# A change to a kernel

A Trainium2 kernel in raw Bass. Each change is traced through the code before it is run; then its result is given, and at the end why.

## The inputs

From the reference program:

~~~python
kernel_name = 'mk_recurrent_d1_jaxref_r2_9564ea'
_drawn_inputs = setup_inputs
def setup_inputs(seed: int=0):
    np.random.seed(seed)
    _w = jnp.asarray
    def _L0_attn_setup():
        import jax, jax.numpy as jnp
        import numpy as np
        D_MODEL = 1024
        N_HEADS = 16
        HEAD_DIM = D_MODEL // N_HEADS
        SCALE = HEAD_DIM ** (-0.5)
        key = jax.random.key(seed)
        ks = jax.random.split(key, 9)
        B, L, D = (4, 2048, D_MODEL)
        s = 1.0 / np.sqrt(D)
        inp = {'x': jax.random.normal(ks[0], (B, L, D), dtype=jnp.float32)}
        inp['Wq'] = jax.random.normal(ks[1], (D, D), dtype=jnp.float32) * s
        inp['bq'] = jnp.zeros((D,), dtype=jnp.float32)
        inp['Wk'] = jax.random.normal(ks[2], (D, D), dtype=jnp.float32) * s
        inp['bk'] = jnp.zeros((D,), dtype=jnp.float32)
        inp['Wv'] = jax.random.normal(ks[3], (D, D), dtype=jnp.float32) * s
        inp['bv'] = jnp.zeros((D,), dtype=jnp.float32)
        inp['Wo'] = jax.random.normal(ks[4], (D, D), dtype=jnp.float32) * s
        inp['bo'] = jnp.zeros((D,), dtype=jnp.float32)
        return inp
    _L0_attn_in = _L0_attn_setup()
    def _L0_ffn_setup():
        import jax, jax.numpy as jnp
        import numpy as np
        E = 8
        K = 2
        CAP = 256
        H = 1024
        F = 4096
        key = jax.random.key(seed)
        ks = jax.random.split(key, 6)
        inp = {'hidden_states': jax.random.normal(ks[0], (2, 512, H), jnp.float32), 'router_w': jax.random.normal(ks[1], (E, H), jnp.float32) * (0.01 / np.sqrt(H)), 'w1': jax.random.normal(ks[2], (F, H), jnp.float32) * (1.0 / np.sqrt(H)), 'b1': jax.random.normal(ks[3], (F,), jnp.float32) * 0.01, 'w2': jax.random.normal(ks[4], (H, F), jnp.float32) * (1.0 / np.sqrt(F)), 'b2': jax.random.normal(ks[5], (H,), jnp.float32) * 0.01}
        return inp
    _L0_ffn_in = _L0_ffn_setup()
    _d = {'L0_attn_x': _L0_attn_in['x'], 'L0_attn_Wq': _L0_attn_in['Wq'], 'L0_attn_bq': _L0_attn_in['bq'], 'L0_attn_Wk': _L0_attn_in['Wk'], 'L0_attn_bk': _L0_attn_in['bk'], 'L0_attn_Wv': _L0_attn_in['Wv'], 'L0_attn_bv': _L0_attn_in['bv'], 'L0_attn_Wo': _L0_attn_in['Wo'], 'L0_attn_bo': _L0_attn_in['bo'], 'L0_ffn_router_w': _L0_ffn_in['router_w'], 'L0_ffn_w1': _L0_ffn_in['w1'], 'L0_ffn_b1': _L0_ffn_in['b1'], 'L0_ffn_w2': _L0_ffn_in['w2'], 'L0_ffn_b2': _L0_ffn_in['b2']}
    _x0 = _d['L0_attn_x']
    _d['L0_attn_x'] = jax.random.normal(jax.random.fold_in(jax.random.key(seed), 1), (4, 1024, 1024), dtype=_x0.dtype)
    del _x0
    return _d
def setup_inputs(seed=0):
    import zlib
    import numpy as np
    out = dict(_drawn_inputs(seed))
    spreads = {'L0_attn_bq': (0.0, 0.432),
     'L0_attn_bk': (0.0, 0.333),
     'L0_attn_bv': (0.0, 0.1),
     'L0_attn_bo': (0.0, 2.0)}
    factors = {'L0_ffn_b1': 8.0, 'L0_ffn_b2': 8.0}
    for name, (base, spread) in spreads.items():
        noise = np.random.default_rng([zlib.crc32(name.encode()), seed]).standard_normal(out[name].shape)
        drawn = base * np.exp(spread * noise) if base else spread * noise
        out[name] = jnp.asarray(drawn.astype(out[name].dtype))
    for name, factor in factors.items():
        out[name] = (out[name] * factor).astype(out[name].dtype)
    return out
~~~

## The kernel

This version passes the check below. Parts that the changes do not touch are left out, as marked.

~~~python
from contextlib import ExitStack
import numpy as np
import concourse.bass as bass
from concourse import mybir
F32 = mybir.dt.float32
F16 = mybir.dt.float16
I32 = mybir.dt.int32
U32 = mybir.dt.uint32
ALU = mybir.AluOpType
ACT = mybir.ActivationFunctionType
AX = mybir.AxisListType
ds = bass.ds
P = 128
TOKENS, D, F = 4096, 1024, 4096
SEQ = 1024
EXPERTS, TOPK, CAPACITY = 8, 2, 256
# ... lines 17 to 19 left out
TILES = TOKENS // P
TOKEN_BLOCKS = TOKENS // 512
SEQ_TILES = SEQ // P
CH = D // P
SLOTS = EXPERTS * CAPACITY
SLOT_TILES = SLOTS // P
BLOCK = 512
BLOCKS = SLOTS // BLOCK
WIDE = SLOTS + P
# ... lines 29 to 40 left out
HI, LO = 0, 1
# ... lines 42 to 46 left out
A_NAMES = ("11", "12", "S2", "S1", "S4", "S3", "22")
# ... lines 48 to 50 left out
DOWN_INTO = (C11, C11, C21, C22, C12, C22, C21)
DOWN_STARTS = (True, True, False, False, False, True, False)
class Chain:
    def __init__(self, eng, sem, base=0):
        self.eng, self.sem, self.base, self.n = eng, sem, base, 0
# ... lines 56 to 58 left out
    def wait(self):
        self.eng.wait_ge(self.sem, self.base + self.n)
# ... lines 61 to 63 left out
def apart(eng):
    eng.nop(nofuse=True)
def build(nc, x, x_t, w_kv, router, w_up, w_down, b_k, b_v, b_q, b_o, b_1, b_2, out):
# ... lines 67 to 69 left out
    xop_dram = nc.dram_tensor("xop_dram", (7, P, 2, 4, BLOCK), F16, kind="Internal").ap()
    xraw_dram = nc.dram_tensor("xraw_dram", (2, P, 2, 4, 2 * BLOCK), F16, kind="Internal").ap()
    up_dram = nc.dram_tensor("up_dram", (2 * GROUPS, 7, P, 2, BLOCK), F16, kind="Internal").ap()
    up_sums = nc.dram_tensor("up_sums", (2 * GROUPS, P, 4, BLOCK), F32, kind="Internal").ap()
    down_sums = nc.dram_tensor("down_sums", (GROUPS, P, 4, 2 * BLOCK), F32, kind="Internal").ap()
# ... lines 75 to 77 left out
    with ExitStack() as ctx:
        def sb(name, shape, dt):
            return ctx.enter_context(nc.sbuf_tensor(name, shape, dt))
        def sem(name):
            return ctx.enter_context(nc.semaphore(name))
        arena = sb("arena", [P, 33 * 1024], F32)
        xnT = sb("xnT", [P, 2, CH, WIDE], F16)
# ... lines 85 to 89 left out
        x_hl = [part(2 + u, 1).bitcast(F16).rearrange("p (h d) -> p h d", h=2) for u in range(2)]
        xT = [part(4 + u, 1).bitcast(F16).rearrange("p (h c t) -> p h c t", h=2, c=CH) for u in range(2)]
        k_raw, k_exp, v_raw = part(6, 1), part(7, 1), part(8, 1)
        kv_hl = part(9, 1).bitcast(F16).rearrange("p (h e) -> p h e", h=2)
# ... lines 94 to 99 left out
        spare = sb("spare", [P, BLOCK], F32)
# ... lines 101 to 120 left out
        X_NAMES = list(X_AT)
# ... lines 122 to 128 left out
        UP_AT = {"11": 0, "12": 1, "22": 2, "S1": 0, "S4": 1, "S2": 2, "S3": 3}
# ... lines 130 to 136 left out
        def stored(eng, units):
            for u in range(3):
                last = [i for i in range(units) if i % 3 == u][-1:]
# ... lines 140 to 168 left out
        iota_i = xnT_f[:, 1024 * CH + 4 * N4 + 1100:1024 * CH + 4 * N4 + 1100 + P].bitcast(I32)
        ones_f = xnT_f[:, 1024 * CH + 4 * N4 + 1300:1024 * CH + 4 * N4 + 1300 + P]
# ... lines 171 to 173 left out
        xt_in = [xnT_f[:, 4 * 1024 * u:4 * 1024 * (u + 1)].rearrange("p (c t) -> p c t", c=CH) for u in range(2)]
        kv_stage = [xnT_f[:, 13824 + 1024 * c:13824 + 1024 * (c + 1)] for c in range(3)] + [part(n, 1) for n in (10, 11, 14, 15)]
        kv_first = part(16, 1).bitcast(F16).rearrange("p (h e) -> p h e", h=2)
        x_hl_third = part(14, 1).bitcast(F16).rearrange("p (h d) -> p h d", h=2)
        ident = sb("ident", [P, P], F16)
        nident = sb("nident", [P, P], F16)
# ... lines 180 to 186 stand in the diff
        rw_sum = sb("rw_sum", [P, EXPERTS], F32)
        routing = sb("routing", [P, 2 * TILES * EXPERTS + 2 * TOPK * TILES], F32)
# ... lines 189 to 193 left out
        bq_c = sb("bq_c", [P, CH], F32)
        b1_c = sb("b1_c", [P, F // P], F32)
        zero_c = sb("zero_c", [P, 1], F16)
        nothing = part(16, 1)[:, 0:BLOCK // 2]
        rw_in = table(0, "p (c e) -> p c e", c=CH, e=EXPERTS)
# ... lines 199 to 208 left out
        rank_kept = sb("rank_kept", [P, TILES + 2], F32)
# ... lines 210 to 217 left out
        bank = [ctx.enter_context(nc.psum_tensor(f"pair{i}", [P, 2 * BLOCK], F32)) for i in range(4)]
# ... lines 219 to 221 left out
        const_ready = sem("const_ready")
# ... lines 223 to 237 left out
        front_done, front_read = sem("front_done"), sem("front_read")
        sum_loaded, sum_stored = [sem(f"sum_loaded{u}") for u in range(3)], [sem(f"sum_stored{u}") for u in range(3)]
        sum_made, root_step = sem("sum_made"), sem("root_step")
# ... lines 241 to 247 stand in the diff
        win_ready, win_stored = sem("win_ready"), sem("win_stored")
        tail_stored = sem("tail_stored")
        x_filled = sem("x_filled")
# ... lines 251 to 334 left out
        def scores(u):
            return bank[2][:, u * BLOCK:(u + 1) * BLOCK]
        def by_token(u):
            n = (BLOCK // P) * (EXPERTS + 1)
            return bank[3][:, u * BLOCK:u * BLOCK + n].rearrange("p (t e) -> p t e", e=EXPERTS + 1)
        TRANSPOSED, KEPT = ((bank[0], bank[1]), (bank[0], bank[0]), (bank[0], bank[0])), (bank[2], bank[3])
        def turned(t, h):
            return 2 * t + h + 1
        def kept_in(t, h):
            return 6 + 2 * t + h + 1
        def split_ready(eng, q):
# ... lines 346 to 356 stand in the diff
                if b >= 2:
                    sp.wait_ge(scores_done if half else xt_half, b - 1)
                c = slice(CH // 2 * half, CH // 2 * (half + 1))
# ... lines 360 to 365 left out
            def load_x(t):
                if t >= 2:
                    sp.wait_ge(kxlo_ready, t - 1)
# ... lines 369 to 402 left out
            pairs = sp.value_load(loops_i[0:1, 0:1], min_val=3, max_val=TILES // 2)
# ... lines 404 to 407 left out
            with sp.Fori(0, tails) as n:
                at_n = nc.s_assert_within(kept + n * P, 0, SLOTS)
                apart(sp)
                sp.dma_start(win_dram[:, :, ds(at_n, P)], no_sums.unsqueeze(1).to_broadcast((P, CH, P)))\
                  .then_inc(tail_stored, 16)
            sp.wait_ge(tail_stored, 16 * tails + 16)
            apart(sp)
            def load_next(t, u):
                sp.wait_ge(kxlo_ready, t + 1)
                apart(sp)
                sp.dma_start(x_in[u], x_tiles[(t + 2) % TILES]).then_inc(kx_loaded[u], 16)
            def store_sums(t, u):
                at = sp.value_load(start_i[0:1, ds(t, 1)], min_val=0, max_val=SLOTS)
                sp.wait_ge(win_ready, t + 2)
# ... lines 422 to 435 stand in the diff
                if a >= US:
                    b = a - US
# ... lines 438 to 440 left out
                src = (up_sums if name[0] == "S" else w_up)[k, :, UP_AT[name], :]
                sp.dma_start(up_at(a), src).then_inc(up_loaded[a % US], 16)
            def load_down_op(d):
# ... lines 444 to 449 left out
                src = (down_sums[n] if name[0] == "T" else w_down[n].rearrange("p (b c) n -> p b (c n)", b=4))
                sp.dma_start(down_stage[d % DS], src[:, DOWN_AT[name], :]).then_inc(down_loaded[d % DS], 16)
# ... lines 452 to 464 left out
            def load_row(src):
                sp.dma_start(b_row, src.to_broadcast((P, D))).then_inc(row_loaded, 16)
# ... lines 467 to 475 left out
                for i in tiles:
                    sp.dma_start(fs(i, half), s_dram[HALF_TILES * half + i]).then_inc(fs_loaded[i], 16)
# ... lines 478 to 492 stand in the diff
            save_up(0, range(7))
            def save_x_sum(i, name):
# ... lines 495 to 535 left out
            for j in range(7):
# ... lines 537 to 543 left out
                for h in (HI, LO):
                    src = (xop_dram[X_NAMES.index(name), :, h] if name[0] == "T"
                           else xraw_dram[c // 4][:, h, :, s:s + BLOCK])
                    sp.dma_start(x_op(name)[:, h], src).then_inc(x_loaded[j], 16)
# ... lines 548 to 581 left out
        def _(pool):
# ... lines 583 to 595 left out
            nc.gpsimd.iota(iota_i, [[1, P]], base=0, channel_multiplier=0)
            nc.gpsimd.iota(meta[:, :, 0], [[P, TILES]], base=0, channel_multiplier=1)
            nc.gpsimd.memset(meta_s[:, :, 0], NO_ROW)
            nc.gpsimd.memset(meta_s[:, :, 1], 0)
            ch.link(nc.gpsimd.memset(ident[:, :], 0.0))
# ... lines 601 to 603 left out
            nc.gpsimd.affine_select(out=before[:, :], in_=ones[:, :], pattern=[[1, P]], compare_op=ALU.is_gt,
                                    fill=0.0, base=0, channel_multiplier=-1)
            ch.link(nc.gpsimd.affine_select(out=ident[:, :], in_=ident[:, :], pattern=[[-1, P]],
# ... lines 607 to 616 stand in the diff
            def load_unit(u):
                kind, n, c = UNITS[u]
                src = w_up[n] if kind == "up" else w_down[n].rearrange("p (b c) n -> p b (c n)", b=4)
                pool.dma_start(unit_at(u), src[:, :, c * (BLOCK // 2):(c + 1) * (BLOCK // 2)]).then_inc(sum_loaded[u % 3], 16)
            def store_unit(u):
                kind, n, c = UNITS[u]
                to = up_sums[n] if kind == "up" else down_sums[n]
                pool.wait_ge(sum_made, 4 * u + 4)
                pool.dma_start(to[:, :, c * (BLOCK // 2):(c + 1) * (BLOCK // 2)], unit_at(u)).then_inc(sum_stored[u % 3], 16)
# ... lines 626 to 653 left out
            pool.wait_ge(front_done, kept_in(2, LO))
            load_unit(1)
            for u in range(in_time):
# ... lines 657 to 663 stand in the diff
            def save_s(n, sums):
                half = n // GROUPS
                for c, added in sums:
                    pool.wait_ge(down_added, 14 * n + added)
                    tile = HALF_TILES * half + PAIRS * (c // 2)
                    e = slice((c % 2) * BLOCK, (c % 2 + 1) * BLOCK)
# ... lines 670 to 676 left out
            for i, n in enumerate((0, 1, 2, 3, 4, 5, 6, 8)):
                if n > FFN_GROUPS - 1:
                    save_s(FFN_GROUPS - 1, FIRST_SUMS + LAST_SUMS)
                for p in range(8):
                    pool.wait_ge(down_done, 28 * n + 4 * min(p, 6) + 4)
                    if p < 4:
                        t = 4 * i + p
                        pool.indirect_dma_start(
                            meta_dram, bass.IndirectOffsetOnAxis(ap=slot_i[:, t:t + 1].bitcast(U32), axis=0),
                            meta[:, t, :], None, bounds_check=SLOTS - 1, oob_is_err=False).then_inc(meta_stored, 16)
# ... lines 687 to 724 left out
        def _(act):
            act.dma_start(rw_in, router).then_inc(router_loaded, 16)
            def copy(dst, src):
                return nc.scalar.activation(dst, src, ACT.Copy)
            def high_wkv(*qs):
                for q in qs:
                    act.wait_ge(wkv_loaded[q % WL], 16 * (q // WL + 1))
                    nc.scalar.activation(wkv[:, q, HI, :], kv_stage[q % WL], ACT.Copy, scale=WS).then_inc(wkv_hi, 1)
            def high_x(u, n, to):
                act.wait_ge(kx_ready, n)
                nc.scalar.activation(to[:, HI, :], x_in[u], ACT.Copy, scale=XS).then_inc(kxhi_ready, 1)
            def copy_scores(b):
                act.wait_ge(scores_done, b + 1)
                if b >= 2:
                    act.wait_ge(logits_done, b - 1)
                copy(by_expert[b % 2], scores(b % 2)).then_inc(scores_read, 1)
# ... lines 741 to 750 stand in the diff
                e = slice(half * BLOCK, (half + 1) * BLOCK)
                nc.scalar.activation(k_exp[:, e], k_raw[:, e], ACT.Exp)
                nc.scalar.activation(k_raw[:, e], k_raw[:, e], ACT.Relu).then_inc(kexp_ready, 1)
            def high_kv(t, half, to):
# ... lines 755 to 764 stand in the diff
            copy_scores(0)
            copy_turned(0, HI)
            copy_turned(0, LO)
# ... lines 768 to 772 left out
            high_x(1, 2, x_hl[1])
            high_wkv(10, 11)
            copy_turned(1, HI)
# ... lines 776 to 803 left out
            copy_kept(2, HI, ds(at, P))
            copy_kept(2, LO, ds(at, P))
            high_x(1, 4, x_hl[1])
            act.wait_ge(tables_ready, 3)
            kept = act.value_load(start_i[0:1, TILES + 1:TILES + 2], min_val=0, max_val=SLOTS)
            tails = act.value_load(loops_i[0:1, 1:2], min_val=1, max_val=SLOT_TILES + 1)
            with act.Fori(0, tails) as n:
                at = nc.s_assert_within(kept + n * P, 0, SLOTS)
                for h in (HI, LO):
                    copy(xnT[:, h, :, ds(at, P)], zero_c[:, :].unsqueeze(2).to_broadcast((P, CH, P)))
            copy(act_scratch[:, :], zero_c[:, :]).then_inc(x_filled, 1)
# ... lines 815 to 832 stand in the diff
            tile(3, 1)
            pairs = act.value_load(loops_i[0:1, 0:1], min_val=3, max_val=TILES // 2)
            with act.Fori(2, pairs) as g:
# ... lines 836 to 838 left out
            def high_x_sum(i):
                half, s, c, b = 1 - i // 16, i % 16 // 8, i % 8 // 2, i % 2
                act.wait_ge(xsum_done, X_ORDER.index(i) + 1)
                nc.scalar.activation(x_sum(half, s, b)[:, HI, c, :], out_bank(2 * c + b), ACT.Copy).then_inc(xsum_hi, 1)
            def high_up(k, j):
# ... lines 844 to 849 left out
                nc.scalar.activation(up_ring(j)[:, HI, :], up_at(a), ACT.Copy, scale=WM).then_inc(up_hi, 1)
# ... lines 851 to 860 left out
            def keep_product(k, i, dst, j):
                act.wait_ge(up_done, 7 * k + j + 1)
                src = chain_bank(k)
                nc.scalar.activation(dst, in_rows(src), ACT.Copy).then_inc(copy_ready, 1)
# ... lines 865 to 889 left out
            def value(k, i):
# ... lines 891 to 893 left out
                if name == "21":
# ... lines 895 to 897 left out
                    src = chain_bank(k)
                else:
                    act.wait_ge(quad_sum, 4 * k + {"11": 1, "22": 3, "12": 4}[name])
                    src = g_block(name)
                col = f_chunk(k, name)
                if is_attention(k // 2):
                    a = 4 * attention_quad(k) + i
                    to = ("S2", "S1")[i % 2]
                    if i < 2:
                        if k:
                            act.wait_ge(g_lo, made_count(k - 1, to))
# ... lines 909 to 1024 left out
            def down(n):
                half = n // GROUPS
                last = n % GROUPS == GROUPS - 1
# ... lines 1028 to 1056 left out
        @block.vector
        def _(dve):
# ... lines 1059 to 1065 stand in the diff
            nc.vector.tensor_reduce(rw_chunks[:, :, :], rw_in.rearrange("p c e -> p e c"),
                                    AX.X, ALU.add).then_inc(zeros_ready, 1)
            dve.wait_ge(const_ready, 1)
            nc.vector.tensor_copy(iota[:, :], iota_i)
            nc.vector.tensor_reduce(meet.unsqueeze(2), ident[:, :].rearrange("p (i r) -> p r i", r=GROUP)[:, 0:EXPERTS + 1, :],
                                    AX.X, ALU.add).then_inc(zeros_ready, 1)
            own = Chain(dve, dve_route)
            def stats_x(u, n, loaded):
# ... lines 1074 to 1089 left out
                for i in range(3):
# ... lines 1091 to 1095 left out
                    last = i == 2
                    nc.vector.scalar_tensor_tensor(rstd[u][:, :] if last else y, a, 1.5, y, ALU.add, ALU.mult)\
                      .then_inc(rstd_ready if last else root_step, 1)
# ... lines 1099 to 1103 left out
            def low_x(u, n, to):
                dve.wait_ge(kxhi_ready, n)
                nc.vector.scalar_tensor_tensor(to[:, LO, :], x_in[u], XS, to[:, HI, :],
                                               ALU.mult, ALU.subtract).then_inc(kxlo_ready, 1)
# ... lines 1108 to 1135 left out
            def read_k(t, half):
                dve.wait_ge(proj_done, 4 * t + half + 1)
                e = half_row(half)
                nc.vector.scalar_tensor_tensor(k_raw[:, e], out_bank(half), INV_XW, bk_row[:, e],
                                               ALU.mult, ALU.add).then_inc(proj_read, 1)
# ... lines 1141 to 1145 left out
            def read_v(t, half):
                e = half_row(half)
                dve.wait_ge(proj_done, 4 * t + 2 + half + 1)
                nc.vector.scalar_tensor_tensor(v_raw[:, e], out_bank(2 + half), INV_XW, bv_row[:, e],
                                               ALU.mult, ALU.add).then_inc(proj_read, 1)
            def times_k(t, half):
                e = half_row(half)
                dve.wait_ge(proj_read, 4 + 4 * t + 2 + half + 1)
                dve.wait_ge(phik_ready, 2 * t + half + 1)
                nc.vector.tensor_tensor(v_raw[:, e], v_raw[:, e], k_exp[:, e], ALU.mult).then_inc(kv_ready, 1)
            def low_kv(t, half, to):
                e = half_row(half)
                dve.wait_ge(kvhi_ready, 2 * t + half + 1)
                nc.vector.scalar_tensor_tensor(to[:, LO, e], v_raw[:, e], KVS, to[:, HI, e],
                                               ALU.mult, ALU.subtract).then_inc(kvlo_ready, 1)
# ... lines 1161 to 1230 left out
            own.link(nc.vector.tensor_copy(rank[:, 0:TILES], out_bank(6)[:, 0:TILES]))
            own.link(nc.vector.scalar_tensor_tensor(rank_kept[:, 0:TILES], rank[:, 0:TILES], 1.0, kept,
# ... lines 1233 to 1239 stand in the diff
            times_k(1, 1)
            last_tile, count = small[:, 5, :], small[:, 6, :]
# ... lines 1242 to 1246 left out
            own.link(nc.vector.scalar_tensor_tensor(last_tile, tile_kept, 0.0, iota[:, 1:TILES + 1],
# ... lines 1248 to 1260 left out
            own.link(nc.vector.tensor_scalar(loops_f[:, 1:2], run_kept[:, TILES - 1:TILES], -1.0, float(SLOTS),
                                             ALU.mult, ALU.add))
            own.link(nc.vector.tensor_scalar(count[:, 0:SLOT_TILES + 1], iota[:, 0:SLOT_TILES + 1], float(P),
# ... lines 1264 to 1267 left out
            own.link(nc.vector.scalar_tensor_tensor(start, start, -float(NO_ROW), kept, ALU.add, ALU.mult))
            own.link(nc.vector.tensor_scalar(start, start, float(NO_ROW), None, ALU.add))
# ... lines 1270 to 1277 stand in the diff
                for c in range(2):
                    ins = nc.vector.scalar_tensor_tensor(
# ... lines 1280 to 1307 stand in the diff
                for half in range(2):
                    low_kv(t, half, kv_hl)
            dve.wait_ge(front_done, kept_in(0, LO))
# ... lines 1311 to 1315 left out
            low_kv(1, 0, kv_hl)
            low_kv(1, 1, kv_hl)
            phi_k(2, 0)
# ... lines 1319 to 1336 stand in the diff
            times_k(2, 0)
            times_k(2, 1)
            low_kv(2, 0, kv_hl)
            low_kv(2, 1, kv_hl)
            tile(3, 1, 1)
            pairs = dve.value_load(loops_i[0:1, 0:1], min_val=3, max_val=TILES // 2)
            with dve.Fori(2, pairs) as g:
                for u in range(2):
                    tile(2 * g + u, u, g)
            def low_x_sum(i):
                half, s, c, b = 1 - i // 16, i % 16 // 8, i % 8 // 2, i % 2
                dve.wait_ge(xsum_hi, X_ORDER.index(i) + 1)
                to = x_sum(half, s, b)
                nc.vector.scalar_tensor_tensor(to[:, LO, c, :], out_bank(2 * c + b), 1.0, to[:, HI, c, :],
                                               ALU.mult, ALU.subtract).then_inc(xsum_lo, 1)
# ... lines 1352 to 1358 stand in the diff
                nc.vector.scalar_tensor_tensor(up_ring(j)[:, LO, :], up_at(a), WM, up_ring(j)[:, HI, :],
                                               ALU.mult, ALU.subtract).then_inc(up_w[j], 16)
            def low_down(n, j):
                d = 7 * n + j
                dve.wait_ge(down_hi, d + 1)
                nc.vector.scalar_tensor_tensor(down_ring[:, j, :, LO, :], down_stage[d % DS].rearrange("p (c n) -> p c n", c=2),
                                               WM, down_ring[:, j, :, HI, :], ALU.mult, ALU.subtract).then_inc(down_w[j], 16)
# ... lines 1366 to 1440 left out
            def low_g(k, name):
                dve.wait_ge(g_hi, made_count(k, name))
                to = g_ops[:, A_NAMES.index(name), k % 2, :, :]
                nc.vector.scalar_tensor_tensor(to[:, LO, :], g_block(name), CS if is_attention(k // 2) else HS,
                                               to[:, HI, :], ALU.mult, ALU.subtract).then_inc(g_lo, 1)
            def add_down(n, j, h):
                dve.wait_ge(down_done, 28 * n + 4 * j + 2 * h + 2)
                half, w, c = n // GROUPS, n % GROUPS, DOWN_INTO[j]
                to = acc[:, 2 * h:2 * h + 2, c, :]
                src = down_banks(j, h)[:, :].rearrange("p (t e) -> p t e", t=2)
# ... lines 1451 to 1466 left out
            def last_add(j, t):
                dve.wait_ge(down_done, 28 * LAST + 14 * (t // 2) + 2 * j + t % 2 + 1)
                dve.wait_ge(down_added, last_at(j, t) - 1)
                to = acc[:, t, DOWN_INTO[j], :]
                nc.vector.scalar_tensor_tensor(to, down_banks(j, t // 2)[:, (t % 2) * BLOCK:(t % 2 + 1) * BLOCK], 1.0 / (CS * WM),
                                               to, ALU.mult, ALU.add).then_inc(down_added, 1)
# ... lines 1473 to 1484 left out
            def quad(k):
# ... lines 1486 to 1488 left out
                last = k % (2 * GROUPS) == 2 * GROUPS - 1
# ... lines 1490 to 1550 left out
            def down(n):
                half = n // GROUPS
                last = n % GROUPS == GROUPS - 1
# ... lines 1554 to 1649 left out
        def _(pe):
            mm = nc.tensor.matmul
# ... lines 1652 to 1657 left out
            def half_scores(b, half):
# ... lines 1659 to 1662 left out
                scores_by_expert(u, range(CH // 2 * half, CH // 2 * (half + 1))).then_inc(scores_done if half else xt_half, 1)
            def scores_by_token(b):
# ... lines 1665 to 1667 left out
                for t in range(BLOCK // P):
                    ins = mm(by_token(u)[:, t, :], by_expert[u][:, t * P:(t + 1) * P], meet, start=True, stop=True)
                ins.then_inc(logits_done, 1)
            def turn(t, h, src):
                for c in range(CH):
# ... lines 1673 to 1681 stand in the diff
                e = slice((n % 2) * BLOCK, (n % 2 + 1) * BLOCK)
                for c in chunks:
                    for i, (a, b) in enumerate(PASSES):
                        ins = mm(out_bank(n), xT[u][:, a, c, :], wkv[:, (n // 2) * CH + c, b, e],
                                 start=(c == first and i == 0), stop=(c == last and i == 2), skip_group_check=True)
                if c == last:
                    ins.then_inc(proj_done, 1)
            def arriving(v, *chunks, first=0):
                for c in chunks:
                    split_ready(pe, CH * v + c)
# ... lines 1692 to 1701 left out
            mm(out_bank(7)[:, 0:EXPERTS], ones_f, rw_chunks[:, :, 0], start=True, stop=True).then_inc(sums_w_done, 1)
            half_scores(0, 1)
            pe.wait_ge(const_ready, 1)
            pe.wait_ge(kxhi_ready, 1)
            turn(0, HI, x_hl[0])
            pe.wait_ge(kxlo_ready, 1)
# ... lines 1708 to 1710 left out
            pe.wait_ge(front_read, turned(0, LO))
# ... lines 1712 to 1719 left out
            pe.wait_ge(proj_read, 4 + 2)
# ... lines 1721 to 1723 left out
            pe.wait_ge(front_read, turned(1, HI))
            pe.wait_ge(kxlo_ready, 2)
# ... lines 1726 to 1730 left out
            pe.wait_ge(front_read, turned(1, LO))
# ... lines 1732 to 1757 left out
            pe.wait_ge(proj_read, 4 + 3)
            project_chunks(1, 2, range(0, 5))
            pe.wait_ge(proj_read, 4 + 6)
# ... lines 1761 to 1766 left out
            mm(out_bank(5), ones[:, :], picks, start=True, stop=True).then_inc(places_ready, 1)
            pe.wait_ge(front_read, turned(2, HI))
            pe.wait_ge(kxlo_ready, 3)
            turn(2, LO, x_hl_third)
            project_chunks(1, 2, range(7, CH))
            pe.wait_ge(proj_read, 4 + 4)
            project_chunks(1, 3, range(CH))
            pe.wait_ge(front_read, turned(2, LO))
            project_chunks(0, 0, range(0, 3))
            pe.wait_ge(kept_ready, 1)
            pe.wait_ge(logits_read, TOKEN_BLOCKS + 2)
# ... lines 1778 to 1833 stand in the diff
            pe.wait_ge(front_read, kept_in(2, LO))
            pe.wait_ge(tables_ready, 4)
            pe.wait_ge(kvlo_ready, 4)
# ... lines 1837 to 1859 stand in the diff
                for u in range(2):
                    tile(2 * g + u, u)
            def x_sum_product(i):
# ... lines 1863 to 1867 left out
                for m, (name, plus) in enumerate(terms):
                    cc, at = (0 if name[0] == "1" else 4) + c, 2 * BLOCK * half + (BLOCK if name[1] == "2" else 0)
                    for h in (HI, LO):
                        ins = mm(out_bank(2 * c + b), (ident if plus else nident)[:, :], xnT[:, h, cc, at:at + BLOCK],
# ... lines 1872 to 1879 stand in the diff
            for i in X_ORDER[4:6]:
                x_sum_product(i)
            pe.wait_ge(kvlo_ready, 4 * pairs + 2)
# ... lines 1883 to 1889 stand in the diff
                if k == 2 * GROUPS:
# ... lines 1891 to 1895 left out
                for c in range(4):
                    for a, b in PASSES:
                        ins = mm(out_to, w[:, a, c * P:(c + 1) * P], x_in_op[:, b, c, :],
# ... lines 1899 to 2019 left out
~~~

## The check

Each version is built for the chip and then run in the instruction-level simulator with its race detector on. The run must end, and the outputs must be finite and agree with the reference within bounds. A version can fail by a data race, a semaphore race, a deadlock, NaN or inf, wrong values, a read of memory that it has not written, or a refusal by the build. The simulator fills memory that was never written with NaN and refuses most reads of bytes that still belong to an earlier tile.

## Change 1, to the kernel above

~~~diff
--- before.py
+++ after.py
@@ -180,7 +180,7 @@
         before = xnT_f[:, 13568:13568 + P // 2].bitcast(F16)
         ones = xnT_f[:, 13632:13632 + P // 2].bitcast(F16)
         iota = spare[:, 0:P]
-        select = [spare[:, P * (u + 1):P * (u + 2)].bitcast(F16).rearrange("p (w t) -> p w t", w=2) for u in range(2)]
+        select = [spare[:, P * (u + 1):P * (u + 1) + P // 2].bitcast(F16) for u in range(2)]
         upto = [spare[:, P * 3 + P // 2 * u:P * 3 + P // 2 * (u + 1)].bitcast(F16) for u in range(2)]
         rw_f = xnT_f[:, 16896:16896 + CH * GROUP].rearrange("p (c e) -> p c e", c=CH)
         no_sums = xnT_f[:, 17152:17152 + P]
@@ -241,7 +241,7 @@
         kx_loaded = [sem(f"kx_loaded{u}") for u in range(2)]
         stats_ready, var_ready, rstd_ready = (sem(n) for n in ("stats_ready", "var_ready", "rstd_ready"))
         kx_ready, kxhi_ready, kxlo_ready = sem("kx_ready"), sem("kxhi_ready"), sem("kxlo_ready")
-        stage_done, stage_dve, stage_act = sem("stage_done"), sem("stage_dve"), sem("stage_act")
+        kv_summed, sums_read, rows_turned = sem("kv_summed"), sem("sums_read"), sem("rows_turned")
         proj_done, proj_read = sem("proj_done"), sem("proj_read")
         kexp_ready, phik_ready = sem("kexp_ready"), sem("phik_ready")
         kv_ready, kvhi_ready, kvlo_ready = sem("kv_ready"), sem("kvhi_ready"), sem("kvlo_ready")
@@ -346,11 +346,8 @@
             eng.wait_ge(wkv_ready, q + 1)
         def all_chunks(pair):
             return pair[:, :].rearrange("p (c t) -> p c t", c=CH)
-        def read_selected(copy, u, s, pair, at, signal):
-            c = slice(4 * (s % 2), 4 * (s % 2) + 4)
-            both = bank[pair][:, :].rearrange("p (c w t) -> p c w t", c=4, w=2)
-            copy(xT[u][:, s // 2, c, :], both[:, :, 0, :])
-            copy(xnT[:, s // 2, c, at], both[:, :, 1, :]).then_inc(signal, 1)
+        def kept_bank(u, h):
+            return bank[2 + u] if h else bank[3 - u]
         @block.sync
         def _(sp):
             def load_xt(b, half):
@@ -422,14 +419,27 @@
                 sp.wait_ge(win_stored, 16 * t + 32)
                 apart(sp)
                 sp.dma_start(win_dram[:, :, ds(at, P)], window[u]).then_inc(win_stored, 16)
+            def turn_rows(t, u):
+                sp.wait_ge(kxlo_ready, t + 1)
+                apart(sp)
+                sp.wait_ge(proj_read, 4 * t)
+                apart(sp)
+                sp.dma_start(xT[u][:, :, :, :].rearrange("p h c t -> p (h c) t"),
+                             x_hl[u][:, :, :].rearrange("p h d -> p (h d)"), transpose=True).then_inc(rows_turned, 16)
+            turn_rows(3, 1)
+            load_next(3, 1)
             store_sums(1, 1)
-            load_next(3, 1)
             store_sums(2, 0)
+            turn_rows(4, 0)
             store_sums(3, 1)
+            load_next(4, 0)
             with sp.Fori(2, pairs) as g:
                 for u in range(2):
-                    load_next(2 * g + u, u)
+                    turn_rows(2 * g + u + 1, 1 - u)
                     store_sums(2 * g + u, u)
+                    load_next(2 * g + u + 1, 1 - u)
+            sp.wait_ge(rows_turned, 32 * pairs)
+            apart(sp)
             def load_up_op(a):
                 k, j = a // 7 % (2 * GROUPS), a % 7
                 name = UP_A[j]
@@ -478,15 +488,14 @@
             sp.wait_ge(proj_done, 8 * pairs)
             for a in range(US):
                 load_up_op(a)
-            sp.wait_ge(stage_act, 4 * pairs + 2)
-            sp.wait_ge(stage_dve, 6 * pairs + 2)
+            sp.wait_ge(front_read, kept_in(2 * pairs, LO))
             for c, at, n in ((0, 0, BLOCK), (4, 0, 2 * BLOCK)):
                 for h in (HI, LO):
                     sp.dma_start(xraw_dram[c // 4][:, h, :, 0:n], xnT[:, h, c:c + 4, 2 * BLOCK + at:2 * BLOCK + at + n])\
                       .then_inc(xraw_saved if c else x11_saved, 16)
             last = 2 * pairs
             at = sp.value_load(start_i[0:1, ds(last, 1)], min_val=0, max_val=SLOTS)
-            sp.wait_ge(stage_dve, 6 * pairs + 3)
+            sp.wait_ge(sums_read, 2 * pairs)
             sp.wait_ge(win_stored, 16 * last + 32)
             apart(sp)
             sp.dma_start(win_dram[:, :, ds(at, P)], window[0]).then_inc(sums_stored, 16)
@@ -607,10 +616,7 @@
                                             compare_op=ALU.not_equal, fill=1.0, base=0,
                                             channel_multiplier=1))
             nc.gpsimd.affine_select(out=nident[:, :], in_=nident[:, :], pattern=[[-1, P]],
-                                    compare_op=ALU.not_equal, fill=-1.0, base=0, channel_multiplier=1)
-            for u in range(2):
-                last = nc.gpsimd.tensor_copy(select[u][:, 0, :], ident[:, :])
-            last.then_inc(const_ready, 1)
+                                    compare_op=ALU.not_equal, fill=-1.0, base=0, channel_multiplier=1).then_inc(const_ready, 1)
             pool.dma_start(meta_dram.rearrange("(p t) c -> p t c", p=P), meta_s[:, :, :]).then_inc(meta_filled, 16)
             def unit_at(u):
                 return late_sums if u >= len(UNITS) - LATE_UNITS else sum_ring[u % 3]
@@ -657,7 +663,7 @@
                 make_unit(u)
                 if u + 2 < in_time:
                     if u == 0:
-                        pool.wait_ge(stage_done, 10)
+                        pool.wait_ge(kv_summed, 1)
                     else:
                         pool.wait_ge(sum_stored[(u - 1) % 3], 16 * ((u - 1) // 3 + 1))
                     load_unit(u + 2)
@@ -741,10 +747,10 @@
             def copy_turned(t, h):
                 act.wait_ge(front_done, turned(t, h))
                 copy(xT[t % 2][:, h, :, :], all_chunks(TRANSPOSED[t][h])).then_inc(front_read, 1)
-            def copy_kept(t, h, at):
+            def copy_kept(t, h, at, src=None):
                 act.wait_ge(front_done, kept_in(t, h))
                 apart(act)
-                copy(xnT[:, h, :, at], all_chunks(KEPT[h])).then_inc(front_read, 1)
+                copy(xnT[:, h, :, at], all_chunks(src or KEPT[h])).then_inc(front_read, 1)
             def exp_k(t, half):
                 act.wait_ge(proj_read, 4 + 4 * t + half + 1)
                 act.wait_ge(kv_ready, 2 * t + half + 1)
@@ -755,10 +761,6 @@
                 act.wait_ge(kv_ready, 2 + 2 * t + half + 1)
                 e = slice(half * BLOCK, (half + 1) * BLOCK)
                 nc.scalar.activation(to[:, HI, e], v_raw[:, e], ACT.Copy, scale=KVS).then_inc(kvhi_ready, 1)
-            def read_even(t, u, s, at):
-                act.wait_ge(stage_done, 5 * t + 4 + 1 + s + 1)
-                apart(act)
-                read_selected(copy, 1 - u, s, 2 + (u + 1 + s) % 2, ds(at, P), stage_act)
             high_wkv(0, 1)
             high_x(0, 1, x_hl[0])
             high_wkv(2)
@@ -815,18 +817,18 @@
             act.wait_ge(x_filled, 1)
             exp_k(2, 1)
             at = act.value_load(start_i[0:1, 4:5], min_val=0, max_val=SLOTS)
-            read_even(2, 0, 0, at)
-            read_even(2, 0, 2, at)
+            copy_kept(3, HI, ds(at, P), kept_bank(0, HI))
+            copy_kept(3, LO, ds(at, P), kept_bank(0, LO))
             high_x(0, 5, x_hl[0])
-            act.wait_ge(stage_done, 15)
+            act.wait_ge(kv_summed, 2)
             high_kv(2, 0, kv_hl)
             high_kv(2, 1, kv_hl)
             def tile(t, u):
                 exp_k(t, 0)
                 at = act.value_load(start_i[0:1, ds(t + 2, 1)], min_val=0, max_val=SLOTS)
-                read_even(t, u, 0, at)
+                copy_kept(t + 1, HI, ds(at, P), kept_bank(u, HI))
                 exp_k(t, 1)
-                read_even(t, u, 2, at)
+                copy_kept(t + 1, LO, ds(at, P), kept_bank(u, LO))
                 high_x(u, t + 3, x_hl[u])
                 high_kv(t, 0, kv_hl)
                 high_kv(t, 1, kv_hl)
@@ -1059,7 +1061,7 @@
             nc.vector.memset(nothing, 0.0).then_inc(zeros_ready, 1)
             scratch = [small[:, 0, n:n + 1] for n in range(TILES)]
             for i, (s, n) in enumerate(((logits_read, 2), (proj_read, 4), (win_stored, 48), (tail_stored, 16),
-                         (kv_ready, 2), (stage_dve, 3), (kvlo_ready, 2), (stage_act, 6), (stage_done, 9))):
+                         (kv_ready, 2), (kvlo_ready, 2), (rows_turned, 32))):
                 nc.vector.memset(scratch[i], 0.0).then_inc(s, n)
             dve.wait_ge(router_loaded, 16)
             nc.vector.tensor_copy(rw_f[:, :, 0:EXPERTS], rw_in).then_inc(zeros_ready, 1)
@@ -1233,7 +1235,7 @@
                                                     ALU.add, ALU.mult))
             own.link(nc.vector.tensor_scalar(rank_kept[:, 0:TILES], rank_kept[:, 0:TILES], -1.0, None, ALU.add))
             def kept_columns(u, col):
-                return nc.vector.tensor_scalar(select[u][:, 1, :], iota[:, :], rank_kept[:, ds(col, 1)], None,
+                return nc.vector.tensor_scalar(select[u][:, :], iota[:, :], rank_kept[:, ds(col, 1)], None,
                                                ALU.is_equal)
             for u in range(2):
                 kept_columns(u, u).then_inc(select_ready, 1)
@@ -1270,8 +1272,8 @@
             nc.vector.tensor_copy(slot_i[:, :], start)
             def places(u, t):
                 return nc.vector.tensor_scalar(upto[u][:, :], iota[:, :], rank[:, ds(t, 1)], None, ALU.is_ge)
-            def sums(u, t, n, last=False, steps=1):
-                dve.wait_ge(stage_done, n + 1)
+            def sums(u, t, last=False):
+                dve.wait_ge(kv_summed, t)
                 dve.wait_ge(win_stored, 16 * t + 16)
                 dve.wait_ge(win_ready, t + 1)
                 w = window[u]
@@ -1280,28 +1282,22 @@
                         w[:, 4 * c:4 * c + 4, :],
                         bank[2 + u][:, c * BLOCK:(c + 1) * BLOCK].rearrange("p (c s) -> p c s", c=4), 1.0 / KVS,
                         carry[:, 4 * c:4 * c + 4].unsqueeze(2).to_broadcast((P, 4, P)), ALU.mult, ALU.add)
-                ins.then_inc(stage_dve, steps)
+                ins.then_inc(sums_read, 1)
                 if not last:
-                    dve.wait_ge(stage_dve, 3 * t + 3)
+                    dve.wait_ge(sums_read, t)
                     nc.vector.tensor_scalar(carry[:, :], w[:, :, P - 1], go_on[:, ds(t, 1)], None, ALU.mult)\
                       .then_inc(win_ready, 1)
-            def read_odd(t, u, s, at):
-                dve.wait_ge(stage_done, 5 * t + 4 + 1 + s + 1)
-                read_selected(nc.vector.tensor_copy, 1 - u, s, 2 + (u + 1 + s) % 2, ds(at, P), stage_dve)
             def tile(t, u, g):
                 read_k(t, 0)
-                sums(u, t, 5 * t + 4)
-                at = dve.value_load(start_i[0:1, ds(t + 2, 1)], min_val=0, max_val=SLOTS)
+                sums(u, t)
                 stats_x(u, t + 3, 16 * g + 32)
                 read_k(t, 1)
-                read_odd(t, u, 1, at)
                 norm_x(u, t + 2, t + 3)
                 kept_columns(u, t + 2)
                 places(u, t)
                 phi_k(t, 0)
                 phi_k(t, 1)
                 low_x(u, t + 3, x_hl[u])
-                read_odd(t, u, 3, at)
                 for half in range(2):
                     read_v(t, half)
                     times_k(t, half)
@@ -1319,18 +1315,14 @@
             stats_x(0, 5, 48)
             dve.wait_ge(front_done, kept_in(1, LO))
             kept_columns(1, 3)
-            sums(1, 1, 9, steps=3)
+            sums(1, 1)
             read_k(2, 1)
             low_x(1, 4, x_hl[1])
-            sums(0, 2, 14, steps=3)
+            sums(0, 2)
             phi_k(2, 1)
             read_v(2, 0)
-            dve.wait_ge(x_filled, 1)
-            at = dve.value_load(start_i[0:1, 4:5], min_val=0, max_val=SLOTS)
-            read_odd(2, 0, 1, at)
             norm_x(0, 4, 5)
             places(0, 2)
-            read_odd(2, 0, 3, at)
             kept_columns(0, 4)
             low_x(0, 5, x_hl[0])
             read_v(2, 1)
@@ -1352,7 +1344,7 @@
             last = 2 * pairs
             for i in X_ORDER[:4]:
                 low_x_sum(i)
-            sums(0, last, 10 * pairs + 4, last=True)
+            sums(0, last, last=True)
             def low_up(k, j):
                 a = split_up(k, j)
                 dve.wait_ge(up_hi, a + 1)
@@ -1673,9 +1665,9 @@
                     ins = mm(TRANSPOSED[t][h][:, c * P:(c + 1) * P], src[:, h, c * P:(c + 1) * P], ident[:, :],
                              start=True, stop=True)
                 ins.then_inc(front_done, 1)
-            def keep_x(t, h, src):
+            def keep_x(t, h, src, u, to=None):
                 for c in range(CH):
-                    ins = mm(KEPT[h][:, c * P:(c + 1) * P], src[:, h, c * P:(c + 1) * P], select[t % 2][:, 1, :],
+                    ins = mm((to or KEPT[h])[:, c * P:(c + 1) * P], src[:, h, c * P:(c + 1) * P], select[u][:, :],
                              start=True, stop=True)
                 ins.then_inc(front_done, 1)
             def project_chunks(u, n, chunks, first=0, last=CH - 1):
@@ -1778,56 +1770,46 @@
             mm(out_bank(6)[:, 0:TILES], before[:, :], kept_h[:, :], start=True, stop=True)
             mm(out_bank(7)[:, 0:TILES], ones[:, :], kept_h[:, :], start=True, stop=True).then_inc(ranks_ready, 1)
             project_chunks(0, 0, range(3, CH))
-            def select_x(u, s, pair):
-                for c in range(4):
-                    cc = 4 * (s % 2) + c
-                    ins = mm(bank[pair][:, c * 2 * P:(c + 1) * 2 * P], x_hl[u][:, s // 2, cc * P:(cc + 1) * P],
-                             select[u][:, :, :].rearrange("p w t -> p (w t)"), start=True, stop=True)
-                ins.then_inc(stage_done, 1)
             def project(u, t, n):
                 pe.wait_ge(proj_read, 4 * t + n + 1)
                 project_chunks(u, n, range(CH))
-            def sum_kv(u, par, src=kv_hl, steps=1):
+            def sum_kv(u, par, src=kv_hl):
                 for c in range(CH):
                     for h in (HI, LO):
                         ins = mm(bank[2 + u][:, c * P:(c + 1) * P], src[:, h, c * P:(c + 1) * P], upto[par][:, :],
                                  start=(h == HI), stop=(h == LO))
-                ins.then_inc(stage_done, steps)
+                ins.then_inc(kv_summed, 1)
             def tile(t, u):
-                pe.wait_ge(stage_act, 2 * t + 2)
-                pe.wait_ge(stage_dve, 3 * t + 2)
+                pe.wait_ge(rows_turned, 16 * t)
                 project(u, t, 0)
                 pe.wait_ge(kvlo_ready, 2 * t + 2)
+                pe.wait_ge(front_read, kept_in(t, HI))
                 sum_kv(u, 1 - u)
                 pe.wait_ge(kxlo_ready, t + 2)
-                for s in range(4):
-                    if s == 1:
-                        project(u, t, 1)
-                        pe.wait_ge(stage_dve, 3 * t + 3)
-                    if s == 2:
-                        pe.wait_ge(stage_act, 2 * t + 3)
-                    if s == 3:
-                        project(u, t, 2)
-                        pe.wait_ge(stage_dve, 3 * t + 4)
-                    select_x(1 - u, s, 2 + (u + 1 + s) % 2)
+                pe.wait_ge(front_read, kept_in(t, LO))
+                keep_x(t + 1, HI, x_hl[1 - u], 1 - u, kept_bank(u, HI))
+                project(u, t, 1)
+                pe.wait_ge(sums_read, t)
+                keep_x(t + 1, LO, x_hl[1 - u], 1 - u, kept_bank(u, LO))
+                project(u, t, 2)
                 project(u, t, 3)
             pe.wait_ge(select_ready, 1)
-            keep_x(0, HI, x_hl[0])
-            keep_x(0, LO, x_hl[0])
+            keep_x(0, HI, x_hl[0], 0)
+            keep_x(0, LO, x_hl[0], 0)
             project_chunks(0, 1, range(0, 2))
             pe.wait_ge(select_ready, 2)
             pe.wait_ge(front_read, kept_in(0, HI))
-            keep_x(1, HI, x_hl[1])
+            keep_x(1, HI, x_hl[1], 1)
             project_chunks(0, 1, range(2, 3))
             pe.wait_ge(front_read, kept_in(0, LO))
-            keep_x(1, LO, x_hl[1])
+            keep_x(1, LO, x_hl[1], 1)
             project_chunks(0, 1, range(3, 4))
             pe.wait_ge(select_ready, 3)
             pe.wait_ge(front_read, kept_in(1, HI))
-            keep_x(2, HI, x_hl_third)
+            keep_x(2, HI, x_hl_third, 0)
             project_chunks(0, 1, range(4, 5))
             pe.wait_ge(front_read, kept_in(1, LO))
-            keep_x(2, LO, x_hl_third)
+            keep_x(2, LO, x_hl_third, 0)
             project_chunks(0, 1, range(5, CH))
             pe.wait_ge(proj_read, 4 + 7)
             project_chunks(0, 2, range(0, 1))
@@ -1837,23 +1819,17 @@
             sum_kv(1, 0, src=kv_first)
             project_chunks(0, 2, range(1, 2))
             pe.wait_ge(kvlo_ready, 6)
-            sum_kv(0, 1, steps=5)
+            sum_kv(0, 1)
             project_chunks(0, 2, range(2, CH))
             pe.wait_ge(proj_read, 4 + 8)
             project_chunks(0, 3, range(0, 1))
             pe.wait_ge(kxlo_ready, 4)
-            pe.wait_ge(stage_dve, 6)
-            select_x(1, 0, 3)
+            pe.wait_ge(sums_read, 1)
+            keep_x(3, HI, x_hl[1], 1, kept_bank(0, HI))
             project_chunks(0, 3, range(1, 2))
-            pe.wait_ge(stage_dve, 9)
-            select_x(1, 1, 2)
-            project_chunks(0, 3, range(2, 3))
-            pe.wait_ge(stage_act, 7)
-            select_x(1, 2, 3)
-            project_chunks(0, 3, range(3, 5))
-            pe.wait_ge(stage_dve, 10)
-            select_x(1, 3, 2)
-            project_chunks(0, 3, range(5, CH))
+            pe.wait_ge(sums_read, 2)
+            keep_x(3, LO, x_hl[1], 1, kept_bank(0, LO))
+            project_chunks(0, 3, range(2, CH))
             tile(3, 1)
             pairs = pe.value_load(loops_i[0:1, 0:1], min_val=3, max_val=TILES // 2)
             with pe.Fori(2, pairs) as g:
@@ -1872,8 +1848,7 @@
                                  start=(s == 0 and m == 0 and h == HI),
                                  stop=(m == len(terms) - 1 and h == LO), skip_group_check=True)
                 ins.then_inc(xsum_done, 1)
-            pe.wait_ge(stage_dve, 6 * pairs + 2)
-            pe.wait_ge(stage_act, 4 * pairs + 2)
+            pe.wait_ge(front_read, kept_in(2 * pairs, LO))
             for i in range(4):
                 pe.wait_ge(proj_read, 8 * pairs + (2, 2, 3, 4)[i])
                 x_sum_product(i)
@@ -1883,7 +1858,7 @@
             sum_kv(0, 1)
             for i in X_ORDER[6:]:
                 if i == 4:
-                    pe.wait_ge(stage_dve, 6 * pairs + 3)
+                    pe.wait_ge(sums_read, 2 * pairs)
                 x_sum_product(i)
             def product(k, j, out_to, first):
                 pe.wait_ge(up_w[j], 16 * (k + 1))
~~~

### Trace

1. Hunks in order.
- `select[u]` becomes one 128-wide fp16 matrix.
- `stage_*` semaphores give way to `kv_summed`, `sums_read`, `rows_turned`.
- `kept_bank(u, h)` names PSUM pairs 2 and 3.
- SP gains `turn_rows`, a DMA transpose from `x_hl[u]` to `xT[u]`; `load_next` moves one tile ahead.
- The xraw save and last store wait on `front_read` and `sums_read`.
- Pool drops the identity copies into `select` and waits on `kv_summed`.
- ACT copies both kept halves into `xnT`; the DVE `read_odd` copies go.
- `rows_turned` is seeded with 32.
- PE uses `keep_x` for every tile, in place of `select_x`.

2. Select. `spare[:, P*(u+1):P*(u+1)+P//2]` is 64 fp32 words, or 128 fp16. `kept_columns` writes all of it and `keep_x` reads all of it. For reuse, DVE `kept_columns(u, t+2)` follows `read_k(t,1)`, which needs `proj_done` 4t+2. That follows PE tile t-1, where `keep_x(t)` read the old columns. No conflict.

3. PSUM pairs. For u=1, t=3, `sum_kv(1)` writes pair 3. Before it, `keep_x(3, LO)` used `kept_bank(0,LO)` = pair 2 and HI used pair 3. The line `front_read, kept_in(t, HI)` frees pair 3. Next, `keep_x(4,HI)` goes to `kept_bank(1,HI)` = pair 2, freed by `kept_in(3,LO)`. Then `keep_x(4,LO)` goes to pair 3, freed by `sums_read, 3`. For t=4, u=0, `sum_kv` writes pair 2, freed by `kept_in(4,HI)`. The rotation holds on every trip. In the prologue, `sums_read` 1 frees pair 3 and `sums_read` 2 frees pair 2.

4. Counts. `kv_summed` is 1 after `kv_first`, 2 after `sum_kv(0,1)`, and t in tile t; `sums` waits for t. `sums_read` follows it, and the final `sums(0, last)` brings 2*pairs. Two matmul groups of `front_done` per tile match `kept_in(t,h)` = 7+2t+h. Pool's old wait of 10 was the seed 9 plus the first sum, so `kv_summed, 1` is equal to it.

5. Removed DVE work. From tile 3 on, `xnT` at the kept columns is now written by ACT alone, in order, after `act.wait_ge(x_filled, 1)`. PE's x-sums wait on `front_read, kept_in(2*pairs, LO)`, as does the xraw save. That covers the removed `stage_act`/`stage_dve` waits.

6. Transpose operands. `x_hl[u]` is fp16 with 128 partitions and 2048 elements; the output is `(h c)` = 16 blocks of 128. The Trainium skill's DMA page wants two-byte data, an SBUF destination, a partition count that is a multiple of 16 and an SP or ACT queue; these hold. All such transposes leave from SP, so they are one stream. Whether the builder takes this three-dimensional output cannot be seen here.

7. Is `xT[u]` free? `proj_read, 4*t` with seed 4 and four reads per tile means that tile t-2 is fully read. Its project matmuls are then done. Is `x_hl[u]` overwritten too early? ACT's `high_x(u, t+3, x_hl[u])` follows `exp_k(t,0)`, which needs project(t,0), behind PE's `rows_turned, 16*t`. The data is safe if that wait really means transpose t has ended.

8. Does it mean that? The seed is 32; transpose 3 adds 16 (48), transpose 4 adds 16 (64). PE waits 48 in tile 3. Transpose 4 is issued after `kxlo_ready` 5 and `proj_read` 16. `proj_read` 16 says tile 2 is fully read; `kxlo_ready` 5 comes from `low_x(0, 5, ...)`, ahead of DVE's `tile(3,1,1)`. Between the two, `store_sums(1)` and `store_sums(2)` need `win_ready` 3 and 4, from `sums(1)` and `sums(2)`. None of these depends on transpose 3 having completed: its only consumer is PE tile 3, later in PE order.

9. A middle trip, t=6. `turn_rows(7)` needs `kxlo_ready` 8 and `proj_read` 28, that is, tile 5 read. `low_x` of tile 7 runs in DVE tile 5, fed by ACT tile 5. PE's wait for `rows_turned` 96 opens tile 6, and none of that lies behind it. So transposes 6 and 7 may both be in flight on one semaphore, and the wait for 96 can be met by increments of 7. The last pair, 2*pairs-1 and 2*pairs, has the same shape. SP does not wait on `rows_turned` before the loop ends.

10. Could queue order close it? The Trainium skill's DMA page says completion is not FIFO per issuing engine. It also says that two DMAs in flight on one semaphore let a wait pass before the first has landed; it asks for one semaphore per in-flight slot. The neighbours follow that: `kx_loaded[u]`, `up_loaded[a % US]`, `sum_loaded[u % 3]`. `win_stored` is waited on before each new store. `rows_turned` serves two slots without such a wait.

11. `load_next` shifted. Formerly the last call was `load_next(2*pairs-1)`, loading tile 2*pairs+1. Now it is `load_next(2*pairs, 0)`, loading tile 2*pairs+2 into `x_in[0]`. The last even `stats_x` waits `16*(pairs-1)+32`, which is pairs+1 loads; the even slot now gets pairs+2. No printed line waits for the extra one. The SP tail waits for `rows_turned, 32 * pairs`, which covers the surplus transpose only.

12. Is that harmful? If `x_in[0]` sits in the arena, later code may reuse it and an unordered DMA write may follow. The lines placing `x_in` are left out, so this remains a possible data race, met only after the loop.

13. Deadlock. For t=4, SP needs `kxlo_ready` 6 and `proj_read` 20 for transpose 5; both come from tile 3. The store of 4 needs `sums(4)`, and the load of tile 7 is needed only in DVE tile 5. No cycle appears.

14. Weighing. The shared `rows_turned` is unordered from the first wait, 48 in PE tile 3, on printed lines. The surplus load comes later and rests partly on hidden lines. The forecast is a semaphore race on `rows_turned`, with a data race on `x_in[0]` as the next candidate; the remaining chance is that the detector accepts same-queue transposes as ordered.

Verdict before the run: it fails with a semaphore race (chance of passing: 24 in 100).

### Result

The version failed with a semaphore race.

~~~text
SemaphoreRace: SP (I-249) increments semaphore 160:rows_turned from 64 to 80 and is not ordered after PE (I-19562)'s wait for it >= 64, which can be met by SP (I-213) (incremented it to 64) and also by this update: on hardware the wait may pass after either.
~~~

## Trying a fix

Steps 9 and 10 found it: I-213 is transpose 4, I-249 transpose 5, I-19562 PE's wait for 64 in `tile(4, 0)`. SP must see transpose t end before issuing t+1; this needs no new semaphore. Step 11's surplus load is cut too, keeping the order of the others.

~~~diff
--- before.py
+++ after.py
@@ -431,12 +431,15 @@
             store_sums(1, 1)
             store_sums(2, 0)
+            sp.wait_ge(rows_turned, 48)
+            apart(sp)
             turn_rows(4, 0)
             store_sums(3, 1)
-            load_next(4, 0)
             with sp.Fori(2, pairs) as g:
                 for u in range(2):
+                    load_next(2 * g + u, u)
+                    sp.wait_ge(rows_turned, 16 * (2 * g + u))
+                    apart(sp)
                     turn_rows(2 * g + u + 1, 1 - u)
                     store_sums(2 * g + u, u)
-                    load_next(2 * g + u + 1, 1 - u)
             sp.wait_ge(rows_turned, 32 * pairs)
             apart(sp)
~~~

With the seed of 32, transpose t brings `rows_turned` to 16*t, so each new wait names the previous transpose exactly, and the next increment follows all that PE's wait counted. A transpose needs no later SP work to end, so no cycle arises. Loads 4 to 2*pairs-1 keep their places between stores and transposes. The remaining risk is a fault that the first message hid, in transpose values or in left-out waits. Chance of passing: 77 in 100.

The patched version passed the check.

The run confirms that the count is now ordered in the simulator; it was not run on a chip. The patch cures the race, but gives up two transposes in flight, and SP's later stores and loads queue behind the wait. "SP must see transpose t end before issuing t+1" is too strong: one semaphore per slot, or a wait on PE work past its own wait, would also do. Cutting the surplus load was not tested alone.

## Why change 1 failed

For a wait for at least a count, a later increment is safe when it is ordered after that wait, or after the increments that the wait counted. The Trainium skill's DMA page gives the reason: completion is not FIFO per issuing engine, so two in-flight DMAs on one semaphore can satisfy a wait early. Before the change ACT and DVE copies filled `xT`, each engine with its own count. A chip could project tile 4 from partly stale `xT[0]`: harm, not run.

The trace in hindsight. Steps 9 and 10 decided it. Step 14 placed the first exposure at 48 in tile 3; the message names 64 in tile 4. Steps 8 and 14 went too far there. It is true that transpose 4 waits for nothing behind PE tile 3: its `proj_read` 16 needs only tiles 0 to 2 read. But step 8 missed a wait that bears on the end of transpose 3. Store 1 is issued from SP after transpose 3, and `store_sums(2, 0)` waits for `win_stored` 64, which is the full count of store 1, before transpose 4 is issued. A completion increment lands only after every earlier write from its DMA engine, and a store of 128 partitions runs on all 16 engines, so that count also says that transpose 3 has landed. Transpose 5 has no such cover: the only store between it and transpose 4 is store 3, and SP waits for that one only in `store_sums(4, 0)`, after transpose 5. This fits a message that names 64; the run does not show how the detector treated 48. The patched version makes the order at 48 direct, with its own wait before `turn_rows(4, 0)`.

Step 6's doubt over the transpose operands is settled as far as building and simulating go. The surplus load of steps 11 and 12 is gone from the patched version, so its pass does not show whether that load would have raced; step 12 rested on the left-out placement of `x_in`.

To carry over. When a new DMA stream feeds two buffers through one counting semaphore and its consumer waits for each DMA's count in turn, check that each DMA is issued only after the previous one has landed, or after something the consumer does past its wait for the previous count. A wait showing that the buffer is free does not give that order.
